# Attention scores for the exponential moved to three rotating one-bank PSUM tiles, with a separate PSUM bank for the K, Q and V projections and the ScalarE and TensorE group loops unrolled

A Trainium2 kernel in raw Bass, reviewed for correctness before it was run.

## The reference

~~~python
import numpy as np
import jax
import jax.numpy as jnp
def _softmax(x, axis=-1):
    return jax.nn.softmax(x, axis=axis)
def _gelu(x):
    return jax.nn.gelu(x, approximate=True)
def _silu(x):
    return jax.nn.silu(x)
def _sigmoid(x):
    return jax.nn.sigmoid(x)
def _layernorm(x, axis=-1, eps=1e-05):
    m = jnp.mean(x, axis=axis, keepdims=True)
    v = jnp.var(x, axis=axis, keepdims=True)
    return (x - m) / jnp.sqrt(v + eps)
def _scatter_add(tgt, idx, src, axis=0):
    return tgt.at[idx].add(src)
def _segment_sum(src, seg, n):
    return jax.ops.segment_sum(src, seg, n)
kernel_name = 'mk_xattn_ffn_d1_seqx_r8_4ef74f'
def setup_inputs(seed: int=0):
    np.random.seed(seed)
    _w = jnp.asarray
    def _rec_inputs():
        import jax
        import jax.numpy as jnp
        _rk = jax.random.key(seed)
        x = -0.0002928 + 1 * jax.random.normal(jax.random.fold_in(_rk, 1), (32, 128, 128), jnp.float32)
        _lenS = 128 - jax.random.randint(jax.random.fold_in(_rk, 7), (32,), 0, max(1, 128 // 4) + 1, jnp.int32)
        _lenS2 = 128 - jax.random.randint(jax.random.fold_in(_rk, 8), (32,), 0, max(1, 128 // 4) + 1, jnp.int32)
        _ctx_1024P = jax.random.normal(jax.random.fold_in(_rk, 11), (32, 16, 128), jnp.float32)
        _ctx_1024c = jax.random.dirichlet(jax.random.fold_in(_rk, 511), 0.3 * jnp.ones((16,), jnp.float32), (32, 128))
        _ctx_1024t = jnp.einsum('bsk,bkd->bsd', _ctx_1024c, _ctx_1024P)
        _ctx_1024t = _ctx_1024t * jax.lax.rsqrt(jnp.mean(jnp.square(_ctx_1024t)) + 1e-12) * 0.953939
        ctx_1024 = -1.39393e-06 + 0.999914 * (_ctx_1024t + 0.3 * jax.random.normal(jax.random.fold_in(_rk, 611), (32, 128, 128), jnp.float32))
        _validS = jnp.arange(128)[None, :] < _lenS[:, None]
        _validS2 = jnp.arange(128)[None, :] < _lenS2[:, None]
        _causal = jnp.tril(jnp.ones((128, 128), dtype=bool))
        mask_BxS2_bf1 = jnp.ones((32, 128), dtype=bool)
        return (x, ctx_1024, mask_BxS2_bf1)
    x, ctx_1024, mask_BxS2_bf1 = _rec_inputs()
    def _L0_xattn_setup():
        import jax, jax.numpy as jnp
        import numpy as np
        B, TQ, TKV, C, H = (2, 256, 256, 128, 16)
        HD = C // H
        key = jax.random.key(seed)
        k1, k2, k3, k4, k5 = jax.random.split(key, 5)
        scale = 0.02
        return {'x_q': jax.random.normal(k1, (B, TQ, C), jnp.float32), 'x_kv': jax.random.normal(k2, (B, TKV, C), jnp.float32), 'q_tok_mask': jnp.ones((B, TQ), dtype=bool), 'kv_tok_mask': jnp.ones((B, TKV), dtype=bool), 'Wq': jax.random.normal(k3, (C, C), jnp.float32) * scale, 'Wkv': jax.random.normal(k4, (2 * C, C), jnp.float32) * scale, 'Wc': jax.random.normal(k5, (C, C), jnp.float32) * scale}
    _L0_xattn_all = _L0_xattn_setup()
    _L0_xattn_in = {k: v for k, v in _L0_xattn_all.items() if k in ('Wq', 'Wkv', 'Wc')}
    del _L0_xattn_all
    def _L0_ffn_setup():
        import jax, jax.numpy as jnp
        import numpy as np
        D = 128
        F = 512
        E = 8
        K = 2
        B, S = (4, 256)
        key = jax.random.key(seed)
        ks = jax.random.split(key, 6)
        scale_in = 1.0 / np.sqrt(D)
        scale_mid = 1.0 / np.sqrt(F)
        return {'x': jax.random.normal(ks[0], (B, S, D), dtype=jnp.float32), 'router_w': jax.random.normal(ks[1], (E, D), dtype=jnp.float32) * scale_in, 'w1': jax.random.normal(ks[2], (E, F, D), dtype=jnp.float32) * scale_in, 'b1': jax.random.normal(ks[3], (E, F), dtype=jnp.float32) * 0.01, 'w2': jax.random.normal(ks[4], (E, D, F), dtype=jnp.float32) * scale_mid, 'b2': jax.random.normal(ks[5], (E, D), dtype=jnp.float32) * 0.01}
    _L0_ffn_all = _L0_ffn_setup()
    _L0_ffn_in = {k: v for k, v in _L0_ffn_all.items() if k in ('router_w', 'w1', 'b1', 'w2', 'b2')}
    del _L0_ffn_all
    return {'x': x, 'ctx_1024': ctx_1024, 'mask_BxS2_bf1': mask_BxS2_bf1, 'L0_xattn_Wq': _L0_xattn_in['Wq'], 'L0_xattn_Wkv': _L0_xattn_in['Wkv'], 'L0_xattn_Wc': _L0_xattn_in['Wc'], 'L0_ffn_router_w': _L0_ffn_in['router_w'], 'L0_ffn_w1': _L0_ffn_in['w1'], 'L0_ffn_b1': _L0_ffn_in['b1'], 'L0_ffn_w2': _L0_ffn_in['w2'], 'L0_ffn_b2': _L0_ffn_in['b2']}
def reference(x, ctx_1024, mask_BxS2_bf1, L0_xattn_Wq, L0_xattn_Wkv, L0_xattn_Wc, L0_ffn_router_w, L0_ffn_w1, L0_ffn_b1, L0_ffn_w2, L0_ffn_b2):
    import jax
    import jax.numpy as jnp
    def _L0_xattn_ref(x_q, x_kv, q_tok_mask, kv_tok_mask, Wq, Wkv, Wc):
        import jax, jax.numpy as jnp
        import numpy as np
        B, TQ, TKV, C, H = (2, 256, 256, 128, 16)
        HD = C // H
        b, tq, c = x_q.shape
        tkv = x_kv.shape[1]
        q = (x_q @ Wq.T).reshape(b, tq, H, HD).transpose(0, 2, 1, 3)
        kv = x_kv @ Wkv.T
        k, v = (kv[..., :c], kv[..., c:])
        k = k.reshape(b, tkv, H, HD).transpose(0, 2, 1, 3)
        v = v.reshape(b, tkv, H, HD).transpose(0, 2, 1, 3)
        scores = jnp.einsum('bhqd,bhkd->bhqk', q, k) / jnp.sqrt(jnp.float32(HD))
        mask = (q_tok_mask[:, :, None] & kv_tok_mask[:, None, :])[:, None]
        scores = jnp.where(mask, scores, jnp.float32(-1000000000.0))
        att = jax.nn.softmax(scores, axis=-1)
        y = jnp.einsum('bhqk,bhkd->bhqd', att, v)
        y = y.transpose(0, 2, 1, 3).reshape(b, tq, c)
        return y @ Wc.T
    def _L0_ffn_ref(x, router_w, w1, b1, w2, b2):
        import jax, jax.numpy as jnp
        import numpy as np
        D = 128
        F = 512
        E = 8
        K = 2
        B, S = (4, 256)
        orig_shape = x.shape
        xf = x.reshape(-1, D)
        logits = jnp.einsum('td,ed->te', xf, router_w)
        top_vals, top_idx = jax.lax.top_k(logits, K)
        probs = jax.nn.softmax(top_vals, axis=-1)
        out = jnp.zeros_like(xf)
        for e in range(E):
            w = jnp.sum(jnp.where(top_idx == e, probs, 0.0), axis=-1)
            h = jax.nn.gelu(jnp.einsum('td,fd->tf', xf, w1[e]) + b1[e], approximate=False)
            y = jnp.einsum('tf,df->td', h, w2[e]) + b2[e]
            out = out + w[:, None] * y
        return out.reshape(orig_shape)
    x = x + _L0_xattn_ref(_layernorm(x, axis=-1), ctx_1024, mask_BxS2_bf1, mask_BxS2_bf1, L0_xattn_Wq, L0_xattn_Wkv, L0_xattn_Wc)
    x = x + _L0_ffn_ref(_layernorm(x, axis=-1), L0_ffn_router_w, L0_ffn_w1, L0_ffn_b1, L0_ffn_w2, L0_ffn_b2)
    return x
_drawn_inputs = setup_inputs
def setup_inputs(seed=0):
    import zlib
    import numpy as np
    out = dict(_drawn_inputs(seed))
    spreads = {}
    factors = {'L0_xattn_Wq': 18.569, 'L0_ffn_b1': 8.0, 'L0_ffn_b2': 8.0}
    for name, (base, spread) in spreads.items():
        noise = np.random.default_rng([zlib.crc32(name.encode()), seed]).standard_normal(out[name].shape)
        drawn = base * np.exp(spread * noise) if base else spread * noise
        out[name] = jnp.asarray(drawn.astype(out[name].dtype))
    for name, factor in factors.items():
        out[name] = (out[name] * factor).astype(out[name].dtype)
    return out
~~~

## The kernel before

This version passed the check below.

Parts that the change does not touch are left out, as marked.

~~~python
from contextlib import ExitStack
import concourse.bass as bass
from concourse import mybir
F32 = mybir.dt.float32
BF16 = mybir.dt.bfloat16
U8 = mybir.dt.uint8
I32 = mybir.dt.int32
U32 = mybir.dt.uint32
ALU = mybir.AluOpType
ACT = mybir.ActivationFunctionType
AX = mybir.AxisListType
P = 128
BATCH, SEQ, D = 32, 128, 128
HEADS = 16
HD = D // HEADS
PAIRS = HEADS // 2
GB = 4
GROUPS = BATCH // GB
GT = GB * SEQ
EPS = 1e-5
EXPERTS, FF = 8, 512
FC = FF // P
HALF = P // 2
SLOT = 2 * HD
SIDE_ROW = 6 * SLOT
SHIFT_ROW = SIDE_ROW + 3
ROWS = SIDE_ROW + 6
Q_PARTS = (0, 0, 1, 1, 0, 2)
K_PARTS = (0, 1, 0, 1, 2, 0)
UNITS = HEADS // 4
UW = 4 * SEQ
GAP_STEP = 9
PICKED_STEP = 14
ROUTER_STEPS = 40
DUMMY_STEP = 7
PADS_STEP = 10
TABLE_STEPS = 31
CREDIT = 1
RING = 3
LOOPED = 6
SHIFT_COLS = 6
TOKENS = BATCH * SEQ
TOPK = 2
REGION = TOKENS + P
ROW = D + 2
TILES = TOKENS * TOPK // P + EXPERTS - 1
TABLE = TILES + 5
SCAN_STEPS = 5
TRING = 8
LOOPED_TILES = (TILES - 2) // TRING * TRING
DROPPED = 2 * TOKENS + 1
HEADROOM = 32
# ... lines 53 to 61 left out
def xattn_ffn(nc, x, ctx_t, mask, mask_t, wq_t, wkv_t, wc_t, router_t, w1_t, b1, w2_t, b2, out):
    stack = ExitStack()
    with stack:
        def sb(name, shape, dt=F32):
            return stack.enter_context(nc.sbuf_tensor(name, shape, dt))
        def ps(name, shape, dt=F32):
            return stack.enter_context(nc.psum_tensor(name, shape, dt))
        def sem(name):
            return stack.enter_context(nc.semaphore(name))
# ... lines 71 to 98 left out
        QW, KW = PAIRS * GT, PAIRS * GT // 2
        LAST = (GROUPS - 1) % RING
# ... lines 101 to 167 left out
        over = lone(EXPERTS * (TOKENS // P)).rearrange("p (e j) -> p e j", e=EXPERTS)
        passed, passed2 = (lone(TABLE * EXPERTS).rearrange("p (t e) -> p t e", t=TABLE) for _ in range(2))
        normed_t = [xq_t[:], ctx_sb[2][:]]
        flat = [probs[i][:] for i in range(2)]
        xg_t = [flat[i][:, 0:P] for i in range(2)]
        biased = [flat[i][:, P:P + FF] for i in range(2)]
        hidden = [flat[i][:, P + FF:P + 2 * FF] for i in range(2)]
        y_sum = [flat[i][:, P + 2 * FF:2 * P + 2 * FF] for i in range(2)]
        smax = [ps(f"smax{i}", [P, 2, 2, SEQ]) for i in range(2)]
        sexp = [ps(f"sexp{i}", [P, 4, 2, SEQ]) for i in range(2)]
        prep = ps("prep", [P, GT])
        tail = ps("tail", [P, GT])
        shift_ps = prep[:].bitcast(BF16)
        attn_ps = tail[:].rearrange("p (h q) -> p h q", q=SEQ)
        heads_ps = tail[:].rearrange("p (h c) -> p h c", c=HEADROOM)
        key_terms_d = nc.dram_tensor("key_terms_d", [GROUPS, 6, GT], BF16, kind="Internal").ap()
        query_terms_d = nc.dram_tensor("query_terms_d", [GROUPS, 6, GT], BF16, kind="Internal").ap()
        mask_d = nc.dram_tensor("mask_d", [GROUPS, GT], BF16, kind="Internal").ap()
        dispatch_d = nc.dram_tensor("dispatch_d", [EXPERTS * REGION + P, ROW], F32, kind="Internal").ap()
        result_d = nc.dram_tensor("result_d", [TOPK * TOKENS, D], F32, kind="Internal").ap()
# ... lines 188 to 260 left out
        ffn_loaded = sem("ffn_loaded")
        assert EXPERTS == GROUPS
        STACK_DMAS = len(K_PARTS) + 2 * len(Q_PARTS) + 2
        neg = bf16_parts(-1e9)
        def stacks_ready(eng, g, gp):
            eng.wait_ge(stacks_loaded[gp], 16 * STACK_DMAS * ((g - gp) // RING + 1))
        def ctx_ready(eng, g, gp):
            eng.wait_ge(ctx_loaded[gp], 32 * ((g - gp) // RING + 1))
        up_ps = [smax[i][:].rearrange("p i h q -> p (i h q)") for i in range(2)]
        turned_ps = [sexp[0][:].rearrange("p i h q -> p (i h q)")[:, i * FF:(i + 1) * FF] for i in range(2)]
        down_ps = [sexp[1][:].rearrange("p i h q -> p (i h q)")[:, i * FF:i * FF + D] for i in range(2)]
        xg_ps = [prep[:, 0:P], tail[:, 0:P]]
        before_ps = smax[0][:].rearrange("p i h q -> p (i h q)")[:, 0:BATCH * EXPERTS]
        count_ps = smax[0][:].rearrange("p i h q -> p (i h q)")[:, BATCH * EXPERTS:2 * BATCH * EXPERTS]
        normed_ps = [prep[:], up_ps[1]]
        logits_ps = up_ps[0][:, 0:BATCH * EXPERTS]
        TURNED = {1: (0,), 2: (1, 2), 3: (3, 4)}
        LATE = (5, 6, 7)
        EARLY = BATCH - GB
        LN_PARTS = ((0, 2 * GB), (2 * GB, BATCH), (0, EARLY), (EARLY, BATCH))
        APPLIED = {1: range(0, 9), 2: range(9, 18), 3: range(18, EARLY)}
# ... lines 282 to 285 left out
        def _(sp):
            sp.dma_start(mask_rows8[:], mask).then_inc(masks_loaded, 16)
            sp.dma_start(mask_cols8[:], mask_t).then_inc(masks_loaded, 16)
            sp.dma_start(xs[:, 0:2 * GB, :], x[:, 0:2 * GB, :]).then_inc(x_loaded, 16)
            sp.dma_start(wq_sb[:], wq_t).then_inc(weights_loaded, 16)
            sp.dma_start(wkv_sb[:], wkv_t).then_inc(weights_loaded, 16)
            sp.dma_start(wc_sb[:], wc_t).then_inc(weights_loaded, 16)
            sp.dma_start(router_sb[:], router_t).then_inc(ffn_loaded, 16)
# ... lines 294 to 298 left out
            def load_ctx(g, gp):
                sp.dma_start(ctx_sb[gp][:], ctx_t[:, bass.ds(g * GT, GT)]).then_inc(ctx_loaded[gp], 16)
                sp.dma_start(kmask[gp][:], mask_d[bass.ds(g, 1), :].to_broadcast([P, GT])).then_inc(ctx_loaded[gp], 16)
            def stack_part(gp, part, step, g):
                sp.wait_ge(k_split if step == "k" else q_split, 4 * g + (1, 3, 4)[part])
                for slot in range(len(K_PARTS)):
                    if step == "k" and K_PARTS[slot] == part:
                        sp.dma_start(kstack[gp][SLOT * slot:SLOT * (slot + 1)], kpart[part][:]).then_inc(stacks_loaded[gp], 16)
                    if step == "q" and Q_PARTS[slot] == part:
                        for hp in range(2):
# ... lines 309 to 311 left out
            def load_terms(g, gp):
                for tile, terms, copies in ((kstack[gp], key_terms_d, PAIRS), (qstack[gp], query_terms_d, HEADS)):
                    src = terms[bass.ds(g, 1), :, :].rearrange("g s t -> (g s) t").rearrange("s (o t) -> s o t", o=1)
                    sp.dma_start(tile[SIDE_ROW:ROWS], src.to_broadcast([6, copies, GT])).then_inc(stacks_loaded[gp], 16)
            def load_shift(n, g, gp, b):
                sp.wait_ge(shift_copied, n + 1)
                rows = qstack[gp][SHIFT_ROW:ROWS].rearrange("s i h t -> s (i h) t")
                sp.dma_start(rows[:, :, b * SEQ:(b + 1) * SEQ], shift_t[b % 2][:]).then_inc(shift_loaded[b % 2], 16)
            load_ctx(0, 0)
            load_ctx(1, 1)
# ... lines 322 to 328 left out
            sp.wait_ge(cleared, RING)
            for b in range(GB - 1):
                load_shift(b, 0, 0, b)
            def group(g, gp, next_group, second_next):
                ahead, two_ahead = (gp + 1) % RING, (gp + 2) % RING
                for weights, src in ((w1_sb, w1_t), (w2_sb, w2_t)):
                    sp.dma_start(weights[:, bass.ds(g, 1)], src[:, bass.ds(g, 1)]).then_inc(ffn_loaded, 16)
                if second_next:
                    load_ctx(g + 2, two_ahead)
                    sp.wait_ge(sexp_done, 8 * g + 2)
                    load_terms(g + 2, two_ahead)
                load_shift(GB * g + 3, g, gp, 3)
                if second_next:
                    for part in range(3):
                        stack_part(two_ahead, part, "k", g + 2)
                if next_group:
                    load_shift(GB * g + 4, g + 1, ahead, 0)
                if second_next:
                    stack_part(two_ahead, 0, "q", g + 2)
                if next_group:
                    load_shift(GB * g + 5, g + 1, ahead, 1)
                if second_next:
                    for part in (1, 2):
                        stack_part(two_ahead, part, "q", g + 2)
                if next_group:
                    load_shift(GB * g + 6, g + 1, ahead, 2)
            with sp.Fori(0, LOOPED // RING) as it:
                for gp in range(RING):
                    group(RING * it + gp, gp, True, True)
            group(GROUPS - 2, 0, True, False)
            group(GROUPS - 1, 1, False, False)
            sp.wait_ge(attn_done, BATCH + CREDIT)
            sp.dma_start(b1_sb, b1.to_broadcast([P, EXPERTS * FF])).then_inc(bias_loaded, 16)
            sp.dma_start(b2_sb, b2.to_broadcast([P, EXPERTS * D])).then_inc(bias_loaded, 16)
            sp.wait_ge(table_steps, DUMMY_STEP)
# ... lines 364 to 368 left out
            def load_tile(t, r, reuse):
                if reuse:
                    sp.wait_ge(y_sent[r], ring_count(t - TRING, r))
                at = sp.value_load(start_of[0:1, bass.ds(t, 1)], min_val=0, max_val=EXPERTS * REGION)
                sp.dma_start(xg[r], dispatch_d[bass.ds(at, P), :]).then_inc(xg_loaded[r], 16)
            for t in range(TRING):
                load_tile(t, t, False)
# ... lines 376 to 391 left out
        def _(pool):
            nc.gpsimd.memset(ident[:], 0.0).then_inc(ident_zero, 1)
            nc.gpsimd.memset(ident_b[:], 0.0).then_inc(ident_zero, 1)
            pool.wait_ge(ident_zero, 2)
# ... lines 396 to 451 left out
            for e in range(EXPERTS):
                nc.gpsimd.indirect_dma_start(
                    out=dispatch_d, out_offset=bass.IndirectOffsetOnAxis(ap=pad_at[:, e:e + 1], axis=0),
                    in_=pad_row, in_offset=None).then_inc(pads_sent, 16)
            def store_tile(t, r, first=False):
                if not first:
                    pool.wait_ge(wait_taken, t)
                pool.wait_ge(y_gated, t + 1)
                nc.gpsimd.tensor_tensor(wait_taker[:], zero[:], zero[:], ALU.add).then_inc(wait_taken, 1)
                nc.gpsimd.indirect_dma_start(
                    out=result_d, out_offset=bass.IndirectOffsetOnAxis(ap=xg[r][:, D + 1:D + 2].bitcast(U32), axis=0),
                    in_=y_out[r], in_offset=None, bounds_check=TOPK * TOKENS - 1,
                    oob_is_err=False).then_inc(y_sent[r], 16)
            store_tile(0, 0, True)
            with pool.Fori(0, LOOPED_TILES // TRING) as it:
                for j in range(TRING):
                    store_tile(TRING * it + j + 1, (j + 1) % TRING)
            for t in range(1 + LOOPED_TILES, TILES):
                store_tile(t, t % TRING)
        @block.scalar
        def _(act):
            def copy_xqt(g, first=False):
                act.wait_ge(xqt_done, g + 1)
                if not first:
                    act.wait_ge(q_done, g)
                nc.scalar.activation(xq_t[:], prep[:], ACT.Copy).then_inc(xqt_copied, 1)
            def copy_q(g, first=False):
                act.wait_ge(q_done, g + 1)
                if not first:
                    act.wait_ge(q_split, 4 * g)
                nc.scalar.activation(q32[:], prep[:], ACT.Copy).then_inc(q_copied, 1)
            def copy_v(g, gp, first=False):
                act.wait_ge(v_done, g + 1)
                if not first:
                    act.wait_ge(attn_done, 4 * (g - 1))
                nc.scalar.activation(values[gp][:, :, :, 0:HD],
                                     prep[:].rearrange("p (b h d) -> p b h d", b=GB, d=HD),
                                     ACT.Copy).then_inc(v_copied, 1)
            def copy_shift(n, b, first=False):
                act.wait_ge(shift_turned, n + 1)
                if not first:
                    act.wait_ge(shift_loaded[b % 2], 16 * ((n - b % 2) // 2))
                nc.scalar.activation(shift_t[b % 2][:], shift_ps[0:3 * HEADS, 0:SEQ], ACT.Copy).then_inc(shift_copied, 1)
            def copy_attn(n):
                act.wait_ge(attn_done, n + 1 + CREDIT)
                act.wait_ge(heads_done, n + CREDIT)
                nc.scalar.activation(attn_t[:], attn_ps, ACT.Copy).then_inc(attn_copied, 1)
            def exp(n, np_, u, free):
                act.wait_ge(sexp_done, 2 * n + u + 1)
                if free:
                    act.wait_ge(attn_done, n - 1 + CREDIT)
                w = HEADS * SEQ // 2
                nc.scalar.activation(probs[np_][:, u * w:(u + 1) * w],
                                     sexp[u][:].rearrange("p i h q -> p (i h q)"), ACT.Exp).then_inc(exp_done, 1)
            def copy_yt(n):
                act.wait_ge(yt_done, n + 1)
                act.wait_ge(proj_done, n + CREDIT)
                nc.scalar.activation(y_t[:], prep[:, 0:SEQ], ACT.Copy).then_inc(yt_copied, 1)
            act.wait_ge(values_set, RING)
            for g in range(2):
                copy_xqt(g, g == 0)
                copy_q(g, g == 0)
            copy_v(0, 0, True)
            for b in range(GB - 1):
                copy_shift(b, b, b < 2)
            for u in range(2):
                exp(0, 0, u, False)
            def copy_normed(g):
                part = slice(GB * g, GB * (g + 1))
                act.wait_ge(xqt_done, GROUPS + g + 1)
                if g >= 2:
                    act.wait_ge(logits_done, g - 1)
                nc.scalar.activation(normed_t[g % 2], normed_ps[g % 2], ACT.Copy).then_inc(xqt_copied, 1)
                nc.scalar.activation(rows_out[:, part, 1, 0:D], rows_out[:, part, 0, 0:D], ACT.Copy).then_inc(rows_copied, 1)
            def group(g, gp, next_group, second_next):
                for b in range(GB):
                    n = GB * g + b
                    more = b < GB - 1 or next_group
                    copy_yt(n)
                    copy_attn(n)
                    if more:
                        exp(n + 1, (b + 1) % 2, 0, True)
                    if b == 0 or next_group:
                        copy_shift(n + 3, (b + 3) % GB)
                    if more:
                        exp(n + 1, (b + 1) % 2, 1, True)
                    if b == 1 and second_next:
                        copy_xqt(g + 2)
                    if b == 1 and second_next:
                        copy_q(g + 2)
                    if b == 2 and next_group:
                        copy_v(g + 1, (gp + 1) % RING)
                    for turned in TURNED.get(b, ()) if not next_group else ():
                        copy_normed(turned)
            with act.Fori(0, LOOPED // RING) as it:
                for gp in range(RING):
                    group(RING * it + gp, gp, True, True)
            group(GROUPS - 2, 0, True, False)
            group(GROUPS - 1, 1, False, False)
            copy_yt(BATCH)
            for g in LATE:
                copy_normed(g)
            act.wait_ge(router_steps, GAP_STEP)
            nc.scalar.activation(ratio, gap, ACT.Exp).then_inc(ratio_done, 1)
            def copy_xg(t, i):
                act.wait_ge(xg_turned, t + 1)
                nc.scalar.activation(xg_t[i], xg_ps[i], ACT.Copy).then_inc(xg_copied, 1)
            def gelu(t, i):
                act.wait_ge(hidden_turned, t + 1)
                nc.scalar.activation(hidden[i], turned_ps[i], ACT.Gelu).then_inc(gelu_done, 1)
            def gate_y(t, i, r):
                act.wait_ge(y_summed, t + 1)
                nc.scalar.activation(y_out[r], y_sum[i], ACT.Copy, scale=xg[r][:, D:D + 1]).then_inc(y_gated, 1)
            def tile_step(t, j):
                copy_xg(t + 1, (j + 1) % 2)
# ... lines 567 to 570 left out
            gelu(0, 0)
            with act.Fori(0, LOOPED_TILES // TRING) as it:
                for j in range(TRING):
                    tile_step(TRING * it + j + 1, j + 1)
            for t in range(1 + LOOPED_TILES, TILES):
                tile_step(t, t)
            gate_y(TILES - 1, (TILES - 1) % 2, (TILES - 1) % TRING)
        @block.tensor
        def _(pe):
            def turn_xq(g):
                pe.wait_ge(xq_ready, GB * (g + 1))
                for b in range(GB):
                    last = nc.tensor.transpose(prep[:, b * SEQ:(b + 1) * SEQ], xq[:, b, :], ident[:])
                last.then_inc(xqt_done, 1)
            def project_q(g):
                pe.wait_ge(xqt_copied, g + 1)
                nc.tensor.matmul(prep[:], wq_sb[:], xq_t[:], start=True, stop=True).then_inc(q_done, 1)
            def project_k(g, gp):
                ctx_ready(pe, g, gp)
                nc.tensor.matmul(prep[:], wkv_sb[:, 0:D], ctx_sb[gp][:], start=True, stop=True).then_inc(k_done, 1)
            def project_v(g, gp):
                for b in range(GB):
                    last = nc.tensor.matmul(prep[:, b * D:(b + 1) * D], ctx_sb[gp][:, b * SEQ:(b + 1) * SEQ],
                                            wkv_sb[:, D:2 * D], start=True, stop=True)
                last.then_inc(v_done, 1)
            def turn_shift(n, b):
                pe.wait_ge(shift_split, 4 * (n + 1))
                nc.tensor.transpose(shift_ps[0:SHIFT_COLS * HEADS, 0:SEQ], shift[b % 2][:].rearrange("p s c -> p (s c)"),
                                    ident_b[:]).then_inc(shift_turned, 1)
            def scores_for_max(g, gp, j, free):
                b, u = divmod(j, UNITS)
                if free or j >= 2:
                    pe.wait_ge(max_taken, 4 * UNITS * g + j - 1)
                ks = slice(b * SEQ, (b + 1) * SEQ)
                for i in range(2):
                    for hp in range(2):
                        last = nc.tensor.matmul(smax[j % 2][:, i, hp, :], qstack[gp][0:ROWS, 2 * u + i, hp, ks],
                                                kstack[gp][0:ROWS, 2 * u + i, ks], start=True, stop=True)
                last.then_inc(smax_done, 1)
            def scores_for_exp(n, b, gp, u, free):
                if free:
                    pe.wait_ge(exp_done, 2 * n + u - 1)
                ks = slice(b * SEQ, (b + 1) * SEQ)
                for i in range(4):
                    last = nc.tensor.matmul(sexp[u][:, i, :, :], kstack[gp][0:ROWS, 4 * u + i, ks],
                                            qstack[gp][0:ROWS, 4 * u + i, :, ks], start=True, stop=True)
                last.then_inc(sexp_done, 1)
            def attend(n, b, gp):
                pe.wait_ge(exp_done, 2 * n + 2)
                pe.wait_ge(y_ready, n + 1)
                for h in range(HEADS):
                    rows = slice(HEADROOM * (h % 4), HEADROOM * (h % 4 + 1))
                    last = nc.tensor.matmul(attn_ps[rows, h // 4, :], values[gp][:, b, h, :],
                                            probs[b % 2][:, h * SEQ:(h + 1) * SEQ], start=True, stop=True)
                last.then_inc(attn_done, 1)
            def turn_heads(n):
                pe.wait_ge(attn_copied, n + 1)
                for c in range(HEADS // 4):
                    last = nc.tensor.transpose(tail[:, c * P:(c + 1) * P], attn_t[:, c, :], ident[:])
                last.then_inc(heads_done, 1)
            def turn_y(n):
                pe.wait_ge(y_ready, n + 1)
                nc.tensor.transpose(prep[:, 0:SEQ], y[:].rearrange("p h d -> p (h d)"), ident[:]).then_inc(yt_done, 1)
            def project_y(n):
                pe.wait_ge(yt_copied, n + 1)
                nc.tensor.matmul(prep[:, 0:D], y_t[:], wc_sb[:], start=True, stop=True).then_inc(proj_done, 1)
            def project_router(g):
                pe.wait_ge(xqt_copied, GROUPS + g + 1)
                for b in range(GB):
                    n = GB * g + b
                    last = nc.tensor.matmul(logits_ps[:, n * EXPERTS:(n + 1) * EXPERTS], normed_t[g % 2][:, b * SEQ:(b + 1) * SEQ],
                                            router_sb[:], start=True, stop=True)
                last.then_inc(logits_done, 1)
            def turn_rows(g, finished):
                pe.wait_ge(rows_normed, GB * (g + 1))
                if g >= 2:
                    pe.wait_ge(xqt_copied, GROUPS + g - 1)
                if g % 2 == 0:
                    pe.wait_ge(resid_done, finished + CREDIT)
                for b in range(GB):
                    last = nc.tensor.transpose(normed_ps[g % 2][:, b * SEQ:(b + 1) * SEQ], rows_out[:, GB * g + b, 0, 0:D],
                                               ident[:])
                last.then_inc(xqt_done, 1)
                if g:
                    project_router(g - 1)
# ... lines 656 to 659 left out
            for g in range(2):
                if g:
                    pe.wait_ge(q_copied, g)
                project_k(g, g)
                pe.wait_ge(k_masked, g + 1)
                turn_xq(g)
                project_q(g)
            pe.wait_ge(q_copied, 2)
            project_v(0, 0)
            stacks_ready(pe, 0, 0)
            for b in range(GB):
                for u in range(UNITS):
                    scores_for_max(0, 0, UNITS * b + u, False)
                if b:
                    pe.wait_ge(v_copied, 1) if b == 1 else pe.wait_ge(shift_copied, b - 1)
                    turn_shift(b - 1, b - 1)
            pe.wait_ge(shift_loaded[0], 16)
            for u in range(2):
                scores_for_exp(0, 0, 0, u, False)
            def group(g, gp, next_group, second_next):
                ahead, two_ahead = (gp + 1) % RING, (gp + 2) % RING
                for b in range(GB):
                    n = GB * g + b
                    more = b < GB - 1 or next_group
                    ngp, nb = (gp, b + 1) if b < GB - 1 else (ahead, 0)
                    if b == 0:
                        pe.wait_ge(shift_copied, n + 3)
                    elif b == 1 and second_next:
                        pe.wait_ge(k_masked, g + 3)
                    elif b == 2 and second_next:
                        pe.wait_ge(q_copied, g + 3)
                    elif b == 3 and next_group:
                        pe.wait_ge(v_copied, g + 2)
                    elif next_group or b == 1:
                        pe.wait_ge(shift_copied, n + 3)
                    else:
                        pe.wait_ge(xqt_copied, GROUPS + TURNED[b - 1][-1] // 2 * 2 + 1)
                    turn_y(n)
                    attend(n, b, gp)
                    if more:
                        pe.wait_ge(shift_loaded[nb % 2], 16 * ((n + 1 - nb % 2) // 2 + 1))
                        scores_for_exp(n + 1, nb, ngp, 0, True)
                    if next_group:
                        if b == 0:
                            stacks_ready(pe, g + 1, ahead)
                        scores_for_max(g + 1, ahead, UNITS * b, True)
                    project_y(n)
                    if next_group:
                        scores_for_max(g + 1, ahead, UNITS * b + 1, True)
                    turn_heads(n)
                    if b == 0 or next_group:
                        pe.wait_ge(resid_done, n + 1)
                        turn_shift(n + 3, (b + 3) % GB)
                    if more:
                        scores_for_exp(n + 1, nb, ngp, 1, True)
                    if next_group:
                        scores_for_max(g + 1, ahead, UNITS * b + 2, True)
                    if b < 2 and second_next or b == 2 and next_group:
                        pe.wait_ge(shift_copied, n + 4)
                    if b == 0 and second_next:
                        project_k(g + 2, two_ahead)
                    if b == 1 and second_next:
                        turn_xq(g + 2)
                    if b == 2 and next_group:
                        project_v(g + 1, ahead)
                    if next_group:
                        scores_for_max(g + 1, ahead, UNITS * b + 3, True)
                    if b == 1 and second_next:
                        project_q(g + 2)
                    if b == 1 and not next_group:
                        pe.wait_ge(ffn_loaded, 16 * (1 + 2 * EXPERTS))
                    for turned in TURNED.get(b, ()) if not next_group else ():
                        turn_rows(turned, n)
            with pe.Fori(0, LOOPED // RING) as it:
                for gp in range(RING):
                    group(RING * it + gp, gp, True, True)
            group(GROUPS - 2, 0, True, False)
            group(GROUPS - 1, 1, False, False)
            pe.wait_ge(xqt_copied, GROUPS + LATE[0])
            turn_y(BATCH)
            project_y(BATCH)
            for g in LATE:
                turn_rows(g, BATCH)
            project_router(GROUPS - 1)
            pe.wait_ge(router_steps, PICKED_STEP)
            all_picked = picked.rearrange("p b e -> p (b e)")
            nc.tensor.matmul(before_ps, before[:], all_picked, start=True, stop=True)
            nc.tensor.matmul(count_ps, ones_b[:], all_picked, start=True, stop=True).then_inc(ranks_done, 1)
            def turn_tile(t, i, r, first=False):
                pe.wait_ge(xg_loaded[r], ring_count(t, r))
                if not first:
                    pe.wait_ge(xg_copied, t)
                nc.tensor.transpose(xg_ps[i], xg[r][:, 0:D], ident[:]).then_inc(xg_turned, 1)
            def up(t, i, e):
                pe.wait_ge(xg_copied, t + 1)
                nc.tensor.matmul(up_ps[i], xg_t[i], w1_sb[:].rearrange("p e f -> p (e f)")[:, bass.ds(e * FF, FF)],
                                 start=True, stop=True).then_inc(up_done, 1)
            def turn_hidden(t, i):
                pe.wait_ge(bias_added, t + 1)
                for c in range(FC):
                    last = nc.tensor.transpose(turned_ps[i][:, c * P:(c + 1) * P], biased[i][:, c * P:(c + 1) * P], ident[:])
                last.then_inc(hidden_turned, 1)
            def down(t, i, e):
                pe.wait_ge(gelu_done, t + 1)
                for c in range(FC):
                    last = nc.tensor.matmul(down_ps[i], hidden[i][:, c * P:(c + 1) * P],
                                            w2_sb[:].rearrange("p e c d -> p (e c d)")[:, bass.ds(e * FF + c * D, D)],
                                            start=(c == 0), stop=(c == FC - 1))
                last.then_inc(down_done, 1)
            def expert_reg(t):
                return pe.value_load(expert_of[0:1, bass.ds(t, 1)], min_val=0, max_val=EXPERTS - 1)
# ... lines 771 to 789 left out
        def _(dve):
# ... lines 791 to 812 left out
            def row_moments(part):
                at = slice(*LN_PARTS[part])
                dve.wait_ge(ln_stats, BATCH * (part // 2) + at.stop)
                nc.vector.tensor_tensor(mean_sum[:, at], stats[:, at, 1], stats[:, at, 4], ALU.add).then_inc(ln_moments, 1)
                nc.vector.tensor_tensor(mean_diff[:, at], stats[:, at, 1], stats[:, at, 4], ALU.subtract).then_inc(ln_moments, 1)
                nc.vector.tensor_tensor(moment_sum[:, at], stats[:, at, 2], stats[:, at, 5], ALU.add).then_inc(ln_moments, 1)
                dve.wait_ge(ln_moments, 6 * part + 3)
                nc.vector.tensor_scalar(mean[:, at], mean_sum[:, at], 0.5, None, ALU.mult).then_inc(ln_moments, 1)
                nc.vector.scalar_tensor_tensor(out=diff_sq[:, at], in0=mean_diff[:, at], scalar=0.25, in1=mean_diff[:, at],
                                               op0=ALU.mult, op1=ALU.mult).then_inc(ln_moments, 1)
                nc.vector.tensor_scalar(moment_sum[:, at], moment_sum[:, at], 1.0 / D, EPS,
                                        ALU.mult, ALU.add).then_inc(ln_moments, 1)
                dve.wait_ge(ln_moments, 6 * part + 6)
                nc.vector.tensor_tensor(var_eps[:, at], moment_sum[:, at], diff_sq[:, at], ALU.add).then_inc(ln_var, 1)
            def scale_queries(part):
                at = slice(*LN_PARTS[part])
                dve.wait_ge(ln_rstd, part + 1)
                nc.vector.tensor_tensor(qscale[:, at], rstd[:, at], mask_cols[:, at], ALU.mult).then_inc(ln_scale, 1)
                dve.wait_ge(ln_scale, part + 1)
            def layernorm_apply(g, first=False):
                if not first:
                    dve.wait_ge(xqt_done, g)
                for b in range(GB):
                    n = GB * g + b
                    one = slice(n, n + 1) if isinstance(n, int) else bass.ds(n, 1)
                    nc.vector.tensor_scalar(xq[:, b, :], xs[:, n, :], mean[:, one], qscale[:, one],
                                            ALU.subtract, ALU.mult).then_inc(xq_ready, 1)
            def mask_k(g, gp, first=False):
                dve.wait_ge(k_done, g + 1)
                ctx_ready(dve, g, gp)
                if not first:
                    dve.wait_ge(k_split, 4 * g)
                nc.vector.tensor_tensor(k32[:], prep[:], kmask[gp][:], ALU.mult).then_inc(k_masked, 1)
            def take_max(g, j):
                b, u = divmod(j, UNITS)
                dve.wait_ge(smax_done, 4 * UNITS * g + j + 1)
                dst = negmax[:, 2 * u:2 * u + 2, :]
                nc.vector.tensor_reduce(dst, smax[j % 2][:], AX.X, ALU.max, negate=True).then_inc(max_taken, 1)
            def split_shift(n, b, first=False):
                dve.wait_ge(max_taken, UNITS * (n + 1))
                if not first:
                    dve.wait_ge(shift_turned, n - 1)
# ... lines 855 to 863 left out
            def normalise(n):
                dve.wait_ge(heads_done, n + 1 + CREDIT)
                nc.vector.reciprocal(denom[:], heads_ps[:, :, HD]).then_inc(denom_done, 1)
                dve.wait_ge(denom_done, n + 1)
                dve.wait_ge(yt_done, n + 1)
                nc.vector.tensor_tensor(y[:], heads_ps[:, :, 0:HD],
                                        denom[:].rearrange("p (h o) -> p h o", o=1).to_broadcast([P, HEADS, HD]),
                                        ALU.mult).then_inc(y_ready, 1)
            def residual(n):
                dve.wait_ge(proj_done, n + 1 + CREDIT)
                nc.vector.tensor_tensor(xs_all[:, n, :], xs_all[:, n, :], prep[:, 0:D], ALU.add).then_inc(resid_done, 1)
            dve.wait_ge(x_loaded, 16)
            row_stats(range(2 * GB))
# ... lines 877 to 894 left out
            def norm_row(n):
                nc.vector.tensor_scalar(rows_out[:, n, 0, 0:D], xs[:, n, :], mean[:, n:n + 1], rstd[:, n:n + 1],
                                        ALU.subtract, ALU.mult).then_inc(rows_normed, 1)
            def group(g, gp, next_group, second_next):
                for b in range(GB):
                    n = GB * g + b
# ... lines 901 to 1032 left out
            def add_bias(t, i, e):
                dve.wait_ge(up_done, t + 1)
                nc.vector.tensor_tensor(biased[i], up_ps[i], b1_sb[:, bass.ds(e * FF, FF)], ALU.add).then_inc(bias_added, 1)
            def sum_y(t, i, e):
                dve.wait_ge(down_done, t + 1)
                nc.vector.tensor_tensor(y_sum[i], down_ps[i], b2_sb[:, bass.ds(e * D, D)], ALU.add).then_inc(y_summed, 1)
            def tile_step(t, j):
                add_bias(t, j % 2, expert_reg(t))
# ... lines 1041 to 1056 left out
def kernel(x, ctx_1024, mask_BxS2_bf1, L0_xattn_Wq, L0_xattn_Wkv, L0_xattn_Wc, L0_ffn_router_w, L0_ffn_w1, L0_ffn_b1,
# ... lines 1058 to 1084 left out
    args = [nc.dram_tensor(f"{name}_dram", a.shape, mb.dt.from_np(a.dtype), kind="ExternalInput").ap()
            for name, a in arrays.items()]
    out = nc.dram_tensor("out_dram", (SEQ, BATCH, D), mb.dt.float32, kind="ExternalOutput").ap()
# ... lines 1088 to 1091 left out
~~~

## The change

The change splits each batch's exponential work into four one-bank units that rotate over three PSUM tiles, so that TensorE can refill a bank as soon as ScalarE has drained it. The bank this frees becomes `feed`, which takes the K, Q and V projections and the transposed queries. `prep` is left for the output projection and the shift transposes, and several waits that existed only because of sharing go away or move later. The TensorE and ScalarE group loops become Python loops, in which the bank index `at % EXP_BANKS` is known when the kernel is built.

~~~diff
--- before.py
+++ after.py
@@ -28,8 +28,9 @@
 Q_PARTS = (0, 0, 1, 1, 0, 2)
 K_PARTS = (0, 1, 0, 1, 2, 0)
 UNITS = HEADS // 4
 UW = 4 * SEQ
+EXP_BANKS = 3
 GAP_STEP = 9
 PICKED_STEP = 14
 ROUTER_STEPS = 40
 DUMMY_STEP = 7
@@ -173,9 +174,10 @@
         biased = [flat[i][:, P:P + FF] for i in range(2)]
         hidden = [flat[i][:, P + FF:P + 2 * FF] for i in range(2)]
         y_sum = [flat[i][:, P + 2 * FF:2 * P + 2 * FF] for i in range(2)]
         smax = [ps(f"smax{i}", [P, 2, 2, SEQ]) for i in range(2)]
-        sexp = [ps(f"sexp{i}", [P, 4, 2, SEQ]) for i in range(2)]
+        sexp = [ps(f"sexp{i}", [P, 2, 2, SEQ]) for i in range(EXP_BANKS)]
+        feed = ps("feed", [P, GT])
         prep = ps("prep", [P, GT])
         tail = ps("tail", [P, GT])
         shift_ps = prep[:].bitcast(BF16)
         attn_ps = tail[:].rearrange("p (h q) -> p h q", q=SEQ)
@@ -266,10 +268,10 @@
             eng.wait_ge(stacks_loaded[gp], 16 * STACK_DMAS * ((g - gp) // RING + 1))
         def ctx_ready(eng, g, gp):
             eng.wait_ge(ctx_loaded[gp], 32 * ((g - gp) // RING + 1))
         up_ps = [smax[i][:].rearrange("p i h q -> p (i h q)") for i in range(2)]
-        turned_ps = [sexp[0][:].rearrange("p i h q -> p (i h q)")[:, i * FF:(i + 1) * FF] for i in range(2)]
-        down_ps = [sexp[1][:].rearrange("p i h q -> p (i h q)")[:, i * FF:i * FF + D] for i in range(2)]
+        turned_ps = [sexp[i][:].rearrange("p i h q -> p (i h q)") for i in range(2)]
+        down_ps = [sexp[2][:].rearrange("p i h q -> p (i h q)")[:, 0:D], feed[:, 0:D]]
         xg_ps = [prep[:, 0:P], tail[:, 0:P]]
         before_ps = smax[0][:].rearrange("p i h q -> p (i h q)")[:, 0:BATCH * EXPERTS]
         count_ps = smax[0][:].rearrange("p i h q -> p (i h q)")[:, BATCH * EXPERTS:2 * BATCH * EXPERTS]
         normed_ps = [prep[:], up_ps[1]]
@@ -334,9 +336,9 @@
                 for weights, src in ((w1_sb, w1_t), (w2_sb, w2_t)):
                     sp.dma_start(weights[:, bass.ds(g, 1)], src[:, bass.ds(g, 1)]).then_inc(ffn_loaded, 16)
                 if second_next:
                     load_ctx(g + 2, two_ahead)
-                    sp.wait_ge(sexp_done, 8 * g + 2)
+                    sp.wait_ge(sexp_done, 4 * UNITS * g + 1)
                     load_terms(g + 2, two_ahead)
                 load_shift(GB * g + 3, g, gp, 3)
                 if second_next:
                     for part in range(3):
@@ -473,20 +475,20 @@
             def copy_xqt(g, first=False):
                 act.wait_ge(xqt_done, g + 1)
                 if not first:
                     act.wait_ge(q_done, g)
-                nc.scalar.activation(xq_t[:], prep[:], ACT.Copy).then_inc(xqt_copied, 1)
+                nc.scalar.activation(xq_t[:], feed[:], ACT.Copy).then_inc(xqt_copied, 1)
             def copy_q(g, first=False):
                 act.wait_ge(q_done, g + 1)
                 if not first:
                     act.wait_ge(q_split, 4 * g)
-                nc.scalar.activation(q32[:], prep[:], ACT.Copy).then_inc(q_copied, 1)
+                nc.scalar.activation(q32[:], feed[:], ACT.Copy).then_inc(q_copied, 1)
             def copy_v(g, gp, first=False):
                 act.wait_ge(v_done, g + 1)
                 if not first:
                     act.wait_ge(attn_done, 4 * (g - 1))
                 nc.scalar.activation(values[gp][:, :, :, 0:HD],
-                                     prep[:].rearrange("p (b h d) -> p b h d", b=GB, d=HD),
+                                     feed[:].rearrange("p (b h d) -> p b h d", b=GB, d=HD),
                                      ACT.Copy).then_inc(v_copied, 1)
             def copy_shift(n, b, first=False):
                 act.wait_ge(shift_turned, n + 1)
                 if not first:
@@ -496,14 +498,14 @@
                 act.wait_ge(attn_done, n + 1 + CREDIT)
                 act.wait_ge(heads_done, n + CREDIT)
                 nc.scalar.activation(attn_t[:], attn_ps, ACT.Copy).then_inc(attn_copied, 1)
             def exp(n, np_, u, free):
-                act.wait_ge(sexp_done, 2 * n + u + 1)
+                act.wait_ge(sexp_done, UNITS * n + u + 1)
                 if free:
                     act.wait_ge(attn_done, n - 1 + CREDIT)
-                w = HEADS * SEQ // 2
-                nc.scalar.activation(probs[np_][:, u * w:(u + 1) * w],
-                                     sexp[u][:].rearrange("p i h q -> p (i h q)"), ACT.Exp).then_inc(exp_done, 1)
+                nc.scalar.activation(probs[np_][:, u * UW:(u + 1) * UW],
+                                     sexp[(UNITS * n + u) % EXP_BANKS][:].rearrange("p i h q -> p (i h q)"),
+                                     ACT.Exp).then_inc(exp_done, 1)
             def copy_yt(n):
                 act.wait_ge(yt_done, n + 1)
                 act.wait_ge(proj_done, n + CREDIT)
                 nc.scalar.activation(y_t[:], prep[:, 0:SEQ], ACT.Copy).then_inc(yt_copied, 1)
@@ -513,9 +515,9 @@
                 copy_q(g, g == 0)
             copy_v(0, 0, True)
             for b in range(GB - 1):
                 copy_shift(b, b, b < 2)
-            for u in range(2):
+            for u in range(UNITS):
                 exp(0, 0, u, False)
             def copy_normed(g):
                 part = slice(GB * g, GB * (g + 1))
                 act.wait_ge(xqt_done, GROUPS + g + 1)
@@ -528,25 +530,24 @@
                     n = GB * g + b
                     more = b < GB - 1 or next_group
                     copy_yt(n)
                     copy_attn(n)
-                    if more:
-                        exp(n + 1, (b + 1) % 2, 0, True)
+                    for u in range(2) if more else ():
+                        exp(n + 1, (b + 1) % 2, u, True)
                     if b == 0 or next_group:
                         copy_shift(n + 3, (b + 3) % GB)
-                    if more:
-                        exp(n + 1, (b + 1) % 2, 1, True)
+                    for u in range(2, UNITS) if more else ():
+                        exp(n + 1, (b + 1) % 2, u, True)
                     if b == 1 and second_next:
                         copy_xqt(g + 2)
                     if b == 1 and second_next:
                         copy_q(g + 2)
                     if b == 2 and next_group:
                         copy_v(g + 1, (gp + 1) % RING)
                     for turned in TURNED.get(b, ()) if not next_group else ():
                         copy_normed(turned)
-            with act.Fori(0, LOOPED // RING) as it:
-                for gp in range(RING):
-                    group(RING * it + gp, gp, True, True)
+            for g in range(LOOPED):
+                group(g, g % RING, True, True)
             group(GROUPS - 2, 0, True, False)
             group(GROUPS - 1, 1, False, False)
             copy_yt(BATCH)
             for g in LATE:
@@ -579,19 +580,19 @@
         def _(pe):
             def turn_xq(g):
                 pe.wait_ge(xq_ready, GB * (g + 1))
                 for b in range(GB):
-                    last = nc.tensor.transpose(prep[:, b * SEQ:(b + 1) * SEQ], xq[:, b, :], ident[:])
+                    last = nc.tensor.transpose(feed[:, b * SEQ:(b + 1) * SEQ], xq[:, b, :], ident[:])
                 last.then_inc(xqt_done, 1)
             def project_q(g):
                 pe.wait_ge(xqt_copied, g + 1)
-                nc.tensor.matmul(prep[:], wq_sb[:], xq_t[:], start=True, stop=True).then_inc(q_done, 1)
+                nc.tensor.matmul(feed[:], wq_sb[:], xq_t[:], start=True, stop=True).then_inc(q_done, 1)
             def project_k(g, gp):
                 ctx_ready(pe, g, gp)
-                nc.tensor.matmul(prep[:], wkv_sb[:, 0:D], ctx_sb[gp][:], start=True, stop=True).then_inc(k_done, 1)
+                nc.tensor.matmul(feed[:], wkv_sb[:, 0:D], ctx_sb[gp][:], start=True, stop=True).then_inc(k_done, 1)
             def project_v(g, gp):
                 for b in range(GB):
-                    last = nc.tensor.matmul(prep[:, b * D:(b + 1) * D], ctx_sb[gp][:, b * SEQ:(b + 1) * SEQ],
+                    last = nc.tensor.matmul(feed[:, b * D:(b + 1) * D], ctx_sb[gp][:, b * SEQ:(b + 1) * SEQ],
                                             wkv_sb[:, D:2 * D], start=True, stop=True)
                 last.then_inc(v_done, 1)
             def turn_shift(n, b):
                 pe.wait_ge(shift_split, 4 * (n + 1))
@@ -606,18 +607,19 @@
                     for hp in range(2):
                         last = nc.tensor.matmul(smax[j % 2][:, i, hp, :], qstack[gp][0:ROWS, 2 * u + i, hp, ks],
                                                 kstack[gp][0:ROWS, 2 * u + i, ks], start=True, stop=True)
                 last.then_inc(smax_done, 1)
-            def scores_for_exp(n, b, gp, u, free):
-                if free:
-                    pe.wait_ge(exp_done, 2 * n + u - 1)
+            def scores_for_exp(n, b, gp, u):
+                at = UNITS * n + u
+                if at >= EXP_BANKS:
+                    pe.wait_ge(exp_done, at - EXP_BANKS + 1)
                 ks = slice(b * SEQ, (b + 1) * SEQ)
-                for i in range(4):
-                    last = nc.tensor.matmul(sexp[u][:, i, :, :], kstack[gp][0:ROWS, 4 * u + i, ks],
-                                            qstack[gp][0:ROWS, 4 * u + i, :, ks], start=True, stop=True)
+                for i in range(2):
+                    last = nc.tensor.matmul(sexp[at % EXP_BANKS][:, i, :, :], kstack[gp][0:ROWS, 2 * u + i, ks],
+                                            qstack[gp][0:ROWS, 2 * u + i, :, ks], start=True, stop=True)
                 last.then_inc(sexp_done, 1)
             def attend(n, b, gp):
-                pe.wait_ge(exp_done, 2 * n + 2)
+                pe.wait_ge(exp_done, UNITS * (n + 1))
                 pe.wait_ge(y_ready, n + 1)
                 for h in range(HEADS):
                     rows = slice(HEADROOM * (h % 4), HEADROOM * (h % 4 + 1))
                     last = nc.tensor.matmul(attn_ps[rows, h // 4, :], values[gp][:, b, h, :],
@@ -670,36 +672,30 @@
             for b in range(GB):
                 for u in range(UNITS):
                     scores_for_max(0, 0, UNITS * b + u, False)
                 if b:
-                    pe.wait_ge(v_copied, 1) if b == 1 else pe.wait_ge(shift_copied, b - 1)
+                    if b > 1:
+                        pe.wait_ge(shift_copied, b - 1)
                     turn_shift(b - 1, b - 1)
             pe.wait_ge(shift_loaded[0], 16)
-            for u in range(2):
-                scores_for_exp(0, 0, 0, u, False)
+            for u in range(UNITS):
+                scores_for_exp(0, 0, 0, u)
             def group(g, gp, next_group, second_next):
                 ahead, two_ahead = (gp + 1) % RING, (gp + 2) % RING
                 for b in range(GB):
                     n = GB * g + b
                     more = b < GB - 1 or next_group
                     ngp, nb = (gp, b + 1) if b < GB - 1 else (ahead, 0)
-                    if b == 0:
-                        pe.wait_ge(shift_copied, n + 3)
-                    elif b == 1 and second_next:
-                        pe.wait_ge(k_masked, g + 3)
-                    elif b == 2 and second_next:
-                        pe.wait_ge(q_copied, g + 3)
-                    elif b == 3 and next_group:
-                        pe.wait_ge(v_copied, g + 2)
-                    elif next_group or b == 1:
+                    if next_group or b < 2:
                         pe.wait_ge(shift_copied, n + 3)
                     else:
                         pe.wait_ge(xqt_copied, GROUPS + TURNED[b - 1][-1] // 2 * 2 + 1)
                     turn_y(n)
                     attend(n, b, gp)
                     if more:
                         pe.wait_ge(shift_loaded[nb % 2], 16 * ((n + 1 - nb % 2) // 2 + 1))
-                        scores_for_exp(n + 1, nb, ngp, 0, True)
+                        scores_for_exp(n + 1, nb, ngp, 0)
+                        scores_for_exp(n + 1, nb, ngp, 1)
                     if next_group:
                         if b == 0:
                             stacks_ready(pe, g + 1, ahead)
                         scores_for_max(g + 1, ahead, UNITS * b, True)
@@ -710,18 +706,20 @@
                     if b == 0 or next_group:
                         pe.wait_ge(resid_done, n + 1)
                         turn_shift(n + 3, (b + 3) % GB)
                     if more:
-                        scores_for_exp(n + 1, nb, ngp, 1, True)
+                        scores_for_exp(n + 1, nb, ngp, 2)
+                        scores_for_exp(n + 1, nb, ngp, 3)
                     if next_group:
                         scores_for_max(g + 1, ahead, UNITS * b + 2, True)
-                    if b < 2 and second_next or b == 2 and next_group:
-                        pe.wait_ge(shift_copied, n + 4)
                     if b == 0 and second_next:
+                        pe.wait_ge(v_copied, g + 1)
                         project_k(g + 2, two_ahead)
                     if b == 1 and second_next:
+                        pe.wait_ge(k_masked, g + 3)
                         turn_xq(g + 2)
                     if b == 2 and next_group:
+                        pe.wait_ge(q_copied, min(g + 3, GROUPS))
                         project_v(g + 1, ahead)
                     if next_group:
                         scores_for_max(g + 1, ahead, UNITS * b + 3, True)
                     if b == 1 and second_next:
@@ -729,11 +727,10 @@
                     if b == 1 and not next_group:
                         pe.wait_ge(ffn_loaded, 16 * (1 + 2 * EXPERTS))
                     for turned in TURNED.get(b, ()) if not next_group else ():
                         turn_rows(turned, n)
-            with pe.Fori(0, LOOPED // RING) as it:
-                for gp in range(RING):
-                    group(RING * it + gp, gp, True, True)
+            for g in range(LOOPED):
+                group(g, g % RING, True, True)
             group(GROUPS - 2, 0, True, False)
             group(GROUPS - 1, 1, False, False)
             pe.wait_ge(xqt_copied, GROUPS + LATE[0])
             turn_y(BATCH)
@@ -841,9 +838,9 @@
                 dve.wait_ge(k_done, g + 1)
                 ctx_ready(dve, g, gp)
                 if not first:
                     dve.wait_ge(k_split, 4 * g)
-                nc.vector.tensor_tensor(k32[:], prep[:], kmask[gp][:], ALU.mult).then_inc(k_masked, 1)
+                nc.vector.tensor_tensor(k32[:], feed[:], kmask[gp][:], ALU.mult).then_inc(k_masked, 1)
             def take_max(g, j):
                 b, u = divmod(j, UNITS)
                 dve.wait_ge(smax_done, 4 * UNITS * g + j + 1)
                 dst = negmax[:, 2 * u:2 * u + 2, :]
~~~

## The check

The check is the build for the chip, then a run in the instruction-level simulator with its race detector on. The run must end, and the outputs must be finite and agree with the reference within bounds. The ways it can end:

A. it passes
B. a data race: two accesses to the same memory (SBUF, PSUM or DRAM) that nothing orders, a PSUM bank conflict among them
C. a semaphore race: a wait that different increments can meet, or an increment or clear that is not ordered with a wait and can change what the wait sees
D. deadlock or hang: instructions wait on each other for ever, whether the build finds the cycle, the simulator stops, or the run times out
E. NaN or inf turns up in an output or on the way
F. wrong values: finite, but they differ from the reference by more than the check allows
G. a read of memory that was never written or still holds another tile's data, or an access out of bounds
H. the build refuses the kernel: no space, an operand or instruction that the hardware rules do not allow, or a check of the builder such as low-precision accumulation
I. the chip stops the program with an error

## The review, before the run

**PSUM space.** Two `smax`, three `sexp` (2·2·128 fp32 = 2 KiB each), `feed`, `prep` and `tail` make eight banks. The Trainium skill's PSUM page gives eight per partition, so it fits exactly.

**sexp rotation.** Unit `at = 4n+u` uses bank `at % 3`.
- TensorE waits `exp_done, at - EXP_BANKS + 1`. The exponential of unit `at-3` is what brings the count to `at-2`, so the wait is exact.
- ScalarE waits `sexp_done, UNITS * n + u + 1` and reads the same bank index.
- Heads map as `2*(2u+i)+hp`, and the destination `u * UW` with UW = 512 matches `probs[..., h*SEQ]` in `attend`.
- `attend` waits `exp_done, UNITS * (n + 1)`, which covers all four units.

**Deadlock from three banks for four units.** At iteration n, unit 3 of batch n+1 waits for `exp_done` 4n+5, the first exponential of that batch.
- ScalarE reaches it after `copy_yt(n)` and `copy_attn(n)`. Their producers, and unit 0 itself, were issued earlier on TensorE.
- `copy_shift(n+3)` sits between units 1 and 2 on ScalarE, and TensorE issues `turn_shift(n+3)` before unit 2.
- In the prologue, unit 3 waits for `exp_done` 1, which unit 0 supplies.

No cycle found.

**SP wait.** The stacks of group g-1 are last read by unit 3 of batch 4g-1, at `sexp_done` = 16g. The new `4 * UNITS * g + 1` is past that. Group g reaches it in iteration 4g-1, whose shift load SP issued in its previous group.

**feed.**
- `project_k(g+2)` follows `v_copied, g + 1`.
- `turn_xq` follows `k_masked, g + 3`.
- `project_q` follows `xqt_copied`.
- `project_v(g+1)` follows `q_copied, min(g + 3, GROUPS)`; group 6 caps at 8, which is reachable.

All four readers (`mask_k`, `copy_xqt`, `copy_q`, `copy_v`) were moved to `feed`.

**prep.** The chain is `turn_y`, `copy_yt`, `project_y`, `residual`, `turn_shift`, `copy_shift`, then the next `turn_y`.
- Each step has its own wait, and `shift_copied, n + 3` now closes it on every iteration with `next_group` or b < 2.
- Group 7 keeps its `xqt_copied` waits for b = 2 and 3.
- The first writer of `prep` may now be a bf16 transpose; `copy_shift` reads only 48 of its 96 written rows.

**Least trusted place: the dropped `v_copied` waits.** The old `v_copied, g + 2` at b == 3 also ordered `values` before the next group's `attend`. Among the orderings that now have no direct wait are these three:
- `attend(4(g+1))` reading `values` written by `copy_v(g+1)`.
- Group 6's `project_v(7)` overwriting `feed` after `copy_v(6)`; `q_copied` 8 was already met before `project_v(6)`.
- The FFN's `down_ps[1]` reusing `feed` after `copy_v(7)`.

In each case `copy_v` precedes, in ScalarE program order, an `exp` whose `exp_done` TensorE awaits. `copy_v(6)` ends iteration 22, while the exponentials of batch 24 run in iteration 23. The skill's TensorE page calls the ScalarE queue strict FIFO.

The passing version appears to use the same argument. `sum_y(t)` overwrites `y_sum[i]` after `gate_y(t-2)` through `gelu_done` and `down_done`, and no `y_gated` wait is visible on VectorE. The detector should accept it.

**FFN banks.** `turned_ps` takes `sexp[0]` and `sexp[1]`; `down_ps` takes `sexp[2]` and `feed`. These are four distinct banks. The `sexp` tiles are free after `exp_done` 128 in `attend(31)`, and the accumulating groups do not share a bank.

**Unrolling.** TensorE and ScalarE now use integer g with `gp = g % RING`. The `(g - gp) // RING` counts are unchanged. The other engines' loops use cumulative semaphore counts and are unaffected.

**Numerics.** The matmuls, operands and activation functions are the same, only regrouped.

The remaining risk is an unseen line that still counts `sexp_done` or `exp_done` in twos.

Chances: A 87%, B 6%, C 1%, D 3%, E 0.5%, F 1%, G 0.5%, H 0.5%, I 0.5%.

Forecast: A

## The result

The version passed the check. It also gave the right result on a Trainium2 chip.

## Which parts matter

Each of these was run through the same check:

- the change without its part at lines 338 to 482 (from `sp.wait_ge(sexp_done, 8 * g + 2)`) of the kernel before: read memory that it had not written, or went out of bounds ("RuntimeError: Attempt to read data for psum tensor prep (id: 7) accessed memory that's uninitialized")
- the change without its part at lines 546 to 593 (from `with act.Fori(0, LOOPED // RING) as it:`) of the kernel before: read memory that it had not written, or went out of bounds ("RuntimeError: Attempt to read data for psum tensor feed (id: 6) accessed memory that's uninitialized")
- the change without its part at lines 610 to 693 (from `def scores_for_exp(n, b, gp, u, free):`) of the kernel before: was refused by the build ("IndexError: index 2 for dimension 1 is out of range [0, 2) for [128, 2, 2, 128]. Note bass does not support negative indexing. /   line 1091, in kernel: xattn_ffn(nc, *args, out) /   line 579, in xattn_ffn: @block.tensor")

## Why

The check passed, so every ordering below is accepted by the race detector. The runs with a part left out settle the bank moves and tile shapes only.

**Rotation of `sexp`.** Unit `at = UNITS * n + u` uses bank `at % EXP_BANKS`. ScalarE raises `exp_done` once per unit, in unit order, so the exponential of unit `at-3` brings the count to `at-2`. That is exactly `pe.wait_ge(exp_done, at - EXP_BANKS + 1)`. For unit 3 of a batch, waiting for one less would let TensorE overwrite a bank that ScalarE is still reading (not run). For units 0 to 2 of batch n+1, `attend(n)` has already waited for `exp_done` 4n+4, which covers their waits. ScalarE uses the same formula and waits `sexp_done, UNITS * n + u + 1`.

The tile shape and the matmul loop must change together. With the old `scores_for_exp` kept, `for i in range(4)` indexed a tile of `[128, 2, 2, 128]`, and the build refused it with "index 2 for dimension 1 is out of range".

**Three banks for four units.** Unit 3 of batch n+1 waits for `exp_done` 4n+5, the first exponential of that batch. TensorE issues unit 0 of the batch before unit 3. ScalarE runs that exponential after `copy_yt(n)` and `copy_attn(n)`, whose producers TensorE also issued earlier. None of these waits points backwards.

**`feed`, writer against reader.** `project_k(g+2)`, `turn_xq(g+2)`, `project_q(g+2)` and `project_v(g+1)` follow each other in the bank. They wait in turn for `v_copied, g + 1`, `k_masked, g + 3`, `xqt_copied` and `q_copied, min(g + 3, GROUPS)`. Without the cap, group 6 would wait for 9 copies of q where only 8 are made, and TensorE would hang (not run).

Writers and readers must move together, and two runs show both halves. With the ScalarE reads in `copy_xqt` and `copy_q` left on `prep`, they read bytes of `prep` that nothing had written yet, and the run stopped on uninitialised `prep`. With the four TensorE writers left on `prep`, it stopped on uninitialised `feed`.

**Orderings without a direct wait.** `values` written by `copy_v(g+1)`, and `feed` before `project_v(7)` and before `down_ps[1]`, rest on ScalarE program order. `copy_v(g+1)` runs in iteration 4g+2. The exponentials of batch 4g+4 run in iteration 4g+3, and `attend` of that batch waits `exp_done, UNITS * (n + 1)`. For group 6, `q_copied` 8 is already met, so it does not protect `copy_v(6)`; ScalarE program order with a later ScalarE count that TensorE awaits does. That count can be `exp_done`, or `shift_copied` 27 before `turn_y(24)`. The passing run shows that the detector accepts these orderings.

**`prep`.** Each `turn_y(n)` with `next_group` or `b < 2` waits `shift_copied, n + 3`. The copy that satisfies it belongs to iteration n-1, or to the prologue for n = 0. The last two iterations keep their `xqt_copied` waits.

**What stays open.** The `sp.wait_ge` number was put back to `8 * g + 2` only together with the ScalarE reads, and the run stopped on `prep`. So that number alone is not tested. SP has already waited for `shift_copied` 4g+3 in its previous group, which may cover the old number too (not run).

One leave-out run kept ScalarE's `Fori`, and its result was a memory read, not a refused build. A trip of three groups holds 48 units, and 48 is a multiple of 3, so the bank sequence repeats every trip. Whether unrolling ScalarE's loop is needed is therefore not shown. TensorE's loop was not put back in any run.

## On a chip

Here the chip run also gave the right result, so the main doubt is closed for that run. The Trainium skill's page "PSUM — Partial Sum Buffer" says that engines colliding on one bank and quadrant raise an error and that colliding reads mostly get wrong data, and one good run does not exercise every timing. Whether the change is faster is shown by nothing above.

## The review in hindsight

The review was right, and the deciding step was the search for orderings that the removed `v_copied` waits had carried. It listed three places with "no direct wait" and closed each with ScalarE program order and an awaited `exp_done`, with batch numbers: `copy_v(6)` in iteration 22, the exponentials of batch 24 in iteration 23. It also checked the capped wait `min(g + 3, GROUPS)` against the eight copies that exist.

It confirmed that all four readers had moved to `feed`. The leave-out runs show that this check mattered, because a half-moved bank stops the run on uninitialised PSUM.

Its remaining doubt was an unseen line still counting `sexp_done` or `exp_done` in twos; the pass shows that no such line does harm that the check catches.

## What to carry to other kernels

When work moves to another PSUM bank, list every writer and every reader and check that all of them moved; leaving either side behind here gave a read of uninitialised PSUM. When a tile is made smaller, change the loops that index it in the same step; here the build refused the kernel when a loop still ran past the new size. When a wait is dropped, ask which other buffers it ordered, and find the chain of program order and remaining waits that still covers each one.
